# State-space convolution, expert and adapter low-rank updates, then a gated feed-forward block

A Trainium2 kernel in raw Bass, and a series of changes to it. Each change is traced through the code, then its result is given.

The first part builds convolution kernels from state-space parameters and then, in `phase_a`, walks 32 sequence positions in a software pipeline: PE does the convolution, base, expert and transpose matmuls, while ACT, DVE and Pool split, mask and gate, and SP moves rows. The same turns multiply the gate and up weights and part of the down weights by low-rank scales; the other down tiles follow. The second part takes 512 tokens per trip for 8 trips: x1 tiles are transposed through PSUM banks, projected with gathered adapter rows, and sent through the gated layers into `res`. Most matmul operands are kept as a high and a low part so that three matmul passes stand in for one full-precision product. Each engine has its own program, and only explicit semaphore counts order one engine or transfer against another; two-slot buffers are released by waits on the count of an earlier position.

## The inputs

The reference program's inputs, by name, type and shape:

~~~text
x: float32 [128, 32, 512]
itok_B_8_3872: int32 [128]
itok_B_6_15: int32 [128]
L0_cond_log_dt: float32 [32]
L0_cond_C: float32 [32, 64, 2]
L0_cond_log_A_real: float32 [32, 64]
L0_cond_A_imag: float32 [32, 64]
L0_cond_D: float32 [32]
L0_ffn_W_base: float32 [512, 512]
L0_ffn_b_base: float32 [512]
L0_ffn_W_gate: float32 [8, 512]
L0_ffn_W_thr: float32 [512]
L0_ffn_b_thr: float32 [1]
L0_ffn_A_w: float32 [8, 16, 512]
L0_ffn_B_w: float32 [8, 512, 16]
L1_cond_base_weight: float32 [512, 512]
L1_cond_base_bias: float32 [512]
L1_cond_lora_A_w: float32 [32, 16, 512]
L1_cond_lora_B_w: float32 [32, 512, 16]
L1_ffn_gate_w: float32 [1792, 512]
L1_ffn_gate_su: float32 [1792, 4]
L1_ffn_gate_sv: float32 [4, 512]
L1_ffn_up_w: float32 [1792, 512]
L1_ffn_up_su: float32 [1792, 4]
L1_ffn_up_sv: float32 [4, 512]
L1_ffn_down_w: float32 [512, 1792]
L1_ffn_down_su: float32 [512, 4]
L1_ffn_down_sv: float32 [4, 1792]
~~~

## The kernel

This version passes the check below. Parts that the changes do not touch are left out, as marked.

~~~python
from contextlib import ExitStack
import math
import concourse.bass as bass
from concourse import mybir
F32 = mybir.dt.float32
F32R = mybir.dt.float32r
I32 = mybir.dt.int32
U32 = mybir.dt.uint32
ALU = mybir.AluOpType
ACT = mybir.ActivationFunctionType
AX = mybir.AxisListType
P = 128
BATCH, SEQ, DIM = 128, 32, 512
KD = DIM // P
NSTATE = 64
KROW = 640
EXPERTS, RANK0 = 8, 16
AGW = EXPERTS * RANK0 + EXPERTS + 2
ADAPTERS, RANK1 = 32, 16
HID = 1792
CH = HID // P
LR = 4
GW = HID // KD
SC_MOV = (0, HID, 2 * HID)
SC_STAT = (2 * HID + DIM, 2 * HID + 2 * DIM, 2 * HID + 3 * DIM)
SC_ALL = 3 * HID + 3 * DIM
GT = 512
NG = BATCH * SEQ // GT
UT = 256
LA, LC = 16, 32
PH_S, PH_C, PH_Q, NPH = 0, LA + 2, 2 * LA + 2, 2 * LA + 2 + LC
NDEC = LA + LC
HQ = 16
LOG2E = 1.4426950408889634
MAGIC = 12582912.0
# ... lines 36 to 38 left out
HALF_TURN = 0.5 - 2.0**-24
PASSES = ((0, 0), (0, 1), (1, 0))
H_BANK = ((3, 0), (1, 2))
Z_BANK = (((3, 1), (0, 2)), ((2, 2), (3, 2)))
def wait(eng, sem, value):
    if isinstance(value, int) and value <= 0:
        return
    eng.wait_ge(sem, value)
def build(nc, t):
    ctx = ExitStack()
    with ctx:
        def sem(name):
            return ctx.enter_context(nc.semaphore(name))
        def sb(name, shape, dt=F32, scope=ctx):
            return scope.enter_context(nc.sbuf_tensor(name, shape, dt))
        def ps(name, shape, scope):
            return scope.enter_context(nc.psum_tensor(name, shape, F32))
# ... lines 56 to 63 left out
        idx_f = sb("idx_f", [P, 2 * NG])
        idx_u = sb("idx_u", [P, 2 * NG], U32)
        rowid = sb("rowid", [P, 1])
        a_raw = sb("a_raw", [P, DIM])
        b_raw = sb("b_raw", [P, DIM])
        sa = ExitStack()
        base_r = sb("base_r", [P, 2, KD, DIM], F32R, sa)
        ag_raw = sb("ag_raw", [P, KD, AGW], F32, sa)
        ag_r = sb("ag_r", [P, KD, 2, AGW], F32R, sa)
        ag_sum = sb("ag_sum", [P, AGW], F32, sa)
        moeb_raw = sb("moeb_raw", [P, DIM], F32, sa)
        moeb_r = sb("moeb_r", [P, 2, DIM], F32R, sa)
        mask = sb("mask", [P, DIM], F32, sa)
        bias0 = sb("bias0", [P, DIM], F32, sa)
        len_i = sb("len_i", [P, 1], I32, sa)
        len_f = sb("len_f", [P, 1], F32, sa)
        nbthr = sb("nbthr", [P, 2], F32, sa)
        xa = sb("xa", [P, 2, DIM], F32, sa)
        um = sb("um", [P, 2, KD, P], F32, sa)
        ut_r = sb("ut_r", [P, 2, 2, KD, P], F32R, sa)
        small = sb("small", [P, 2, 64], F32, sa)
        hw = sb("hw", [P, P], F32, sa)
        hwt_r = sb("hwt_r", [P, 2, 2, P], F32R, sa)
        scales_r = sb("scales_r", [P, SC_ALL], F32R, sa)
        mask_t = sb("mask_t", [P, KD, P], F32, sa)
        len_row = sb("len_row", [P, P], I32, sa)
        len_rowf = sb("len_rowf", [P, P], F32, sa)
        place = sb("place", [P, KD], F32, sa)
        s4 = ExitStack()
        pack = sb("pack", [P, 6, SEQ], F32, s4)
        mult = sb("mult", [P, NPH], F32, s4)
        offs = sb("offs", [P, 5], F32, s4)
        e_in = sb("e_in", [P, 2, SEQ], F32, s4)
# ... lines 97 to 206 left out
        w_done = sem("expert_weights")
        hw_done = sem("h_weighted")
        thw_done = sem("h_transposed")
        hwt_hi = sem("h_high")
        hwt_done = sem("h_split")
        base_done = sem("base_done")
        moe_done = sem("mixture_done")
        xb_done = sem("residual_and_bias")
        x1_done = sem("x1_made")
        xt_in = sem("x1_tile_in")
        res_in = sem("residual_in")
        out_made = sem("out_made")
        out_out = sem("out_stored")
        idx_ready = sem("row_indices")
        idx_step = sem("row_index_step")
        s_b1 = sem("block1_constants_in")
        a_in = sem("adapter_a_in")
        b_in = sem("adapter_b_in")
        proj_hi = sem("proj_high")
# ... lines 226 to 253 left out
        x1_d = nc.dram_tensor("x1_scratch", (BATCH, SEQ, DIM), F32, kind="Internal").ap()
        k_d = nc.dram_tensor("kernel_scratch", (SEQ, 2, KROW), F32, kind="Internal").ap()
# ... lines 256 to 264 left out
        def position(i, off):
            if isinstance(i, int):
                h = 2 * i + off
                return h, h % 2, h // 2
            return 2 * i + off, off % 2, i + off // 2
        def exists(h):
            return not isinstance(h, int) or 0 <= h < SEQ
        DOWN_TURNS = 4
        def down_tile(c):
            return 2 * KD * KD + c, 2, c, 0
        def phase_a(eng, turn):
            for h in range(-5, 2):
                turn(0, h, [])
            for m, first, end in ((1, 1, 5), (0, 5, 9), (None, 9, SEQ // 2 - 3)):
                with eng.Fori(first, end) as i:
                    for off in range(2):
                        turn(i, off, [] if m is None else
                             [(4 * (i - 1) + 2 * off + j, m, 2 * off + j, i - first) for j in range(2)])
            for n, h in enumerate(range(SEQ - 6, SEQ + 1)):
                turn(0, h, [down_tile(2 * n + j) for j in range(2)] if n < DOWN_TURNS else [])
        def at_chunk(c):
            return (c, c % 2, c // 2) if isinstance(c, int) else c
# ... lines 287 to 290 left out
        def _(sp):
# ... lines 292 to 301 left out
            sp.dma_start(bias0[:], t["b_base"].partition_broadcast(P)).then_inc(s_cst, 16)
            def load_x(i, off):
                h, slot, k = position(i, off)
                if exists(h):
                    wait(sp, um_done, h - 1)
                    sp.dma_start(xa[:, slot, :], x_t[bass.ds(h, 1)].rearrange("a p n -> p (a n)")
                                 ).then_inc(x_in[slot], 16)
            sp.dma_start(wstage[:], t["base_wt"].rearrange("(k p) n -> p k n", p=P)).then_inc(s_w0, 16)
            sp.dma_start(ag_raw[:], t["ag_wt"].rearrange("(k p) n -> p k n", p=P)).then_inc(s_w0b, 16)
            sp.dma_start(moeb_raw[:], t["moe_bt"]).then_inc(s_w0b, 16)
# ... lines 312 to 314 left out
            for q in range(4):
                sp.dma_start(scales_raw[32 * q:32 * q + LR, :], t["scales"]).then_inc(s_scl, 16)
            sp.dma_start(bias1[:], t["bias1_cols"]).then_inc(s_b1, 16)
            sp.dma_start(blockmask[:], t["blockmask"]).then_inc(s_b1, 16)
            sp.dma_start(idx_i[:], t["adapter_rows"]).then_inc(s_b1, 16)
            sp.dma_start(rowid[:], t["rank_rows"]).then_inc(s_b1, 16)
            sp.wait_ge(s_kz, 1)
            sp.dma_start(k_d[:, :, 0:P - 1], zeros[:, :, 0:P - 1]).then_inc(s_kout, 16)
            def store_kernels(j):
                sp.wait_ge(s_ks, j + 1)
                for part in range(2):
                    dst = bass.AP(tensor=k_d.tensor, offset=j * (SEQ // 2) * 2 * KROW + part * KROW + P - 1,
                                  ap=[[LC, LA], [2 * KROW, SEQ // 2], [1, LC]])
                    sp.dma_start(dst, k_r[:, part, j * SEQ // 2:(j + 1) * SEQ // 2, :].bitcast(F32)
                                 ).then_inc(s_kout, 16)
            store_kernels(0)
            sp.wait_ge(s_kout, 48)
            def load_toep(i, off):
                h, slot, k = position(i, off)
                if exists(h):
                    wait(sp, conv_done, h - 1)
                    src = bass.AP(tensor=k_d.tensor, offset=h * (2 * KROW), ap=[[1, P], [KROW, 2], [1, DIM]])
                    sp.dma_start(toep[:, slot, :, :].bitcast(F32), src).then_inc(toep_in[slot], 16)
            def load_xr(i, off):
                h, slot, k = position(i, off)
                if exists(h):
                    wait(sp, x1_done, h - 1)
                    sp.dma_start(xr[:, slot, :], x_d[:, bass.ds(h, 1), :].rearrange("b a d -> b (a d)")
                                 ).then_inc(xr_in[slot], 16)
            def store_x1(i, off):
                h, slot, k = position(i, off)
                if exists(h):
                    sp.wait_ge(x1_done, h + 1)
                    sp.dma_start(x1_d[:, bass.ds(h, 1), :].rearrange("b a d -> b (a d)"), x1t[:, slot, :]
                                 ).then_inc(x1_out[slot], 16)
            def turn(i, off, _):
                load_toep(i, off + 3)
                if isinstance(i, int) and off == -3:
                    store_kernels(1)
                    sp.wait_ge(s_kout, 80)
                if isinstance(i, int) and off == 0:
                    sp.wait_ge(s_wsp, 2)
                    sp.dma_start(wstage[:], t["proj_wt"].rearrange("(k p) n -> p k n", p=P)).then_inc(s_proj, 16)
                if not (isinstance(i, int) and 2 * i + off + 5 < 2):
                    load_x(i, off + 5)
                load_xr(i, off + 1)
                store_x1(i, off - 1)
            phase_a(sp, turn)
            for slot in range(2):
                sp.wait_ge(x1_out[slot], 16 * (SEQ // 2))
            def load_xt(g, u):
                s = 2 * g + u
                if u:
                    sp.wait_ge(full[1], 10 * g + 1)
                elif not isinstance(g, int) or g:
                    sp.wait_ge(full[1], 10 * g - 8)
                sp.dma_start(xt[:], x1_tok[bass.ds(s * UT, UT), :].rearrange("(t p) d -> p t d", p=P)
                             ).then_inc(xt_in, 16)
            def load_res(g):
                wait(sp, out_out, 16 * g)
                sp.dma_start(res[:], x1_tok[bass.ds(g * GT, GT), :].rearrange("(t p) d -> p t d", p=P)
                             ).then_inc(res_in, 16)
            def store_out(g):
                sp.wait_ge(out_made, g + 2)
                sp.dma_start(out_tok[bass.ds(g * GT, GT), :].rearrange("(t p) d -> p t d", p=P), res[:]
                             ).then_inc(out_out, 16)
            load_xt(0, 0)
            load_xt(0, 1)
            load_xt(1, 0)
            load_res(0)
            load_xt(1, 1)
            store_out(0)
            with sp.Fori(1, NG - 1) as g:
                load_xt(g + 1, 0)
                load_res(g)
                load_xt(g + 1, 1)
# ... lines 391 to 398 left out
        def _(pool):
            pool.memset(scales_raw[:, 0:SC_STAT[0]], 0.0).then_inc(s_zero, 1)
            pool.wait_ge(s_par, 48)
            pool.wait_ge(s_th, 1)
            def times(v, n0, n1, h0=0, h1=SEQ):
                return (v[:, h0:h1].unsqueeze(2).to_broadcast([P, h1 - h0, n1 - n0]),
                        mult[:, n0:n1].unsqueeze(1).to_broadcast([P, h1 - h0, n1 - n0]), ALU.mult)
# ... lines 406 to 417 left out
            CR, CA, CB, CC, CD = (cw[:, n, :] for n in range(5))
            ci, ea, ai = pack[:, 4, :], e_out[:, 0, :], pack[:, 2, :]
            pool.tensor_tensor(CA, ci, ai, ALU.mult)
            pool.tensor_tensor(CD, ci, ea, ALU.mult)
            pstep(pool.tensor_tensor(CR, pack[:, 3, :], pack[:, 5, :], ALU.mult))
            pool.tensor_tensor(CB, CR, ea, ALU.mult)
            pstep(pool.tensor_tensor(CC, CR, ai, ALU.mult))
            pool.tensor_tensor(CA, CA, CB, ALU.subtract)
            pstep(pool.tensor_tensor(CC, CC, CD, ALU.add))
            pool.tensor_tensor(GR, CA, INV2, ALU.mult)
            pool.tensor_tensor(GI, CC, INV2, ALU.mult).then_inc(s_g, 1)
            pool.wait_ge(s_dec, 1)
            pool.wait_ge(s_sin, SEQ // HQ)
            pool.tensor_tensor(decay[:, :, LA:NDEC], decay[:, :, LA:NDEC], trig[:, :, PH_Q:NPH], ALU.mult
                               ).then_inc(s_fac, 1)
            pool.memset(zeros[:], 0.0).then_inc(s_kz, 1)
            pool.wait_ge(s_mask, 1)
            def mask_x(i, off):
                h, slot, k = position(i, off)
                if exists(h):
                    wait(pool, ut_done, h - 1)
                    pool.wait_ge(x_in[slot], 16 * (k + 1))
                    pool.tensor_tensor(um[:, slot], xa[:, slot].rearrange("p (j b) -> p j b", b=P), mask_t[:],
                                       ALU.mult).then_inc(um_done, 1)
            mask_x(0, 0)
            mask_x(0, 1)
            pool.wait_ge(s_cst, 16 * 8)
            pieces = []
            for m in (1, 0, 2):
                nm, ns = (DIM, HID) if m == 2 else (HID, DIM)
                pieces += [(SC_MOV[m], nm, 32, 64), (SC_MOV[m], nm, 96, 128), (SC_STAT[m], ns, 64, 128)]
            def low_scales(n, masked):
                n0, width, p0, p1 = pieces[n]
                pool.wait_ge(s_thi, 3)
                wait(pool, s_tsp, n)
                pool.wait_ge(um_done, masked)
                whole = scales_raw[p0:p1, n0:n0 + width]
                part = scales_r[p0:p1, n0:n0 + width]
                pool.tensor_tensor(part, whole, part.bitcast(F32), ALU.subtract).then_inc(s_tsp, 1)
                pool.wait_ge(s_tsp, n + 1)
            def add_bias(i, off):
                h, slot, k = position(i, off)
                if exists(h):
                    pool.wait_ge(xr_in[slot], 16 * (k + 1))
                    pool.tensor_tensor(xr[:, slot, :], xr[:, slot, :], bias0[:], ALU.add).then_inc(xb_done, 1)
            def turn(i, off, _):
                early = isinstance(i, int) and 2 * i + off < 2
                if not (early and 2 * i + off + 4 < 2):
                    mask_x(i, off + 4)
                if early:
                    h = 2 * i + off
                    for n in [h + 5] if h < 1 else (6, 7, 8):
                        low_scales(n, max(2, h + 5))
                add_bias(i, off)
            phase_a(pool, turn)
            pool.wait_ge(idx_ready, 1)
            for s in range(2 * NG):
                g, u = divmod(s, 2)
                row = bass.IndirectOffsetOnAxis(ap=idx_u[:, s:s + 1], axis=0)
                if s:
                    pool.wait_ge(full[2], 10 * g + 1 if u else 10 * g - 8)
                pool.indirect_dma_start(a_raw[:], None, t["lora_a"], row).then_inc(a_in, 16)
                wait(pool, bg_split, s)
                pool.indirect_dma_start(b_raw[:], None, t["lora_b"], row).then_inc(b_in, 16)
        @block.scalar
        def _(act):
            def high(out, in_):
                return act.activation(out, in_, ACT.Copy)
            act.wait_ge(s_par, 48)
            act.wait_ge(s_w0, 16)
            act.wait_ge(s_scl, 64)
            act.dma_start(up_w[:], t["up_wt"].rearrange("(k p) i -> p k i", p=P)).then_inc(s_big[1], 16)
            def high_scales(n):
                act.wait_ge(s_scl, 64)
                n0, n1 = (0, *SC_MOV[1:], SC_ALL)[n:n + 2]
                high(scales_r[:, n0:n1], scales_raw[:, n0:n1]).then_inc(s_thi, 1)
            for q in range(SEQ // HQ):
                act.wait_ge(s_red, q + 1)
                hs = slice(q * HQ, (q + 1) * HQ)
                for n0, n1, bias in ((PH_S, PH_C, 0.0), (PH_C, PH_Q, offs[:, 4:5]), (PH_Q, NPH, offs[:, 3:4])):
                    last = act.activation(trig[:, hs, n0:n1], ph_t[:, hs, n0:n1], ACT.Sin,
                                          bias=bias, scale=2 * math.pi)
                last.then_inc(s_sin, 1)
                if q == 0:
# ... lines 502 to 506 left out
            for j in range(2):
                act.wait_ge(s_k, j + 1)
                high(k_r[:, 0, j * SEQ // 2:(j + 1) * SEQ // 2, :],
                     ps_k[j][0:LA, :].rearrange("a (h c) -> a h c", c=LC)).then_inc(s_kh, 1)
            def u_high(i, off):
                h, slot, k = position(i, off)
                if exists(h):
                    act.wait_ge(um_done, h + 1)
                    wait(act, conv_done, h - 1)
                    high(ut_r[:, slot, 0], um[:, slot]).then_inc(ut_hi, 1)
            u_high(0, 0)
            u_high(0, 1)
            act.wait_ge(s_w0, 16)
            high(base_r[:, 0], wstage[:]).then_inc(s_whi, 1)
            act.wait_ge(s_w0b, 32)
            high(ag_r[:, :, 0], ag_raw[:])
            high(moeb_r[:, 0], moeb_raw[:]).then_inc(s_whi, 1)
            def turn(i, off, tiles):
                h, slot, _ = position(i, off)
                p, pslot, _ = position(i, off - 1)
                if exists(p):
                    act.wait_ge(thw_done, p + 1)
                    wait(act, moe_done, p - 1)
                    high(hwt_r[:, pslot, 0], ps_th[:, 0:P]).then_inc(hwt_hi, 1)
                if not (isinstance(i, int) and 2 * i + off + 3 < 2):
                    u_high(i, off + 3)
                if exists(h):
                    act.wait_ge(ag_done, h + 1)
                    wait(act, hw_done, h)
                    act.activation(ag_sum[:], ps_s[:, AGW:2 * AGW], ACT.Copy).then_inc(ag_copied, 1)
                    sm = small[:, slot]
                    act.wait_ge(sh_done, h + 1)
                    act.activation(sm[:, 16:24], sm[:, 8:16], ACT.Exp, accum_out=sm[:, 1:2])
                    act.activation(sm[:, 2:3], ag_sum[:, EXPERTS * RANK0 + EXPERTS:EXPERTS * RANK0 + EXPERTS + 1],
                                   ACT.Exp, bias=nbthr[:, 1:2], scale=-1.0).then_inc(ex_done, 1)
                n, nslot, _ = position(i, off + 1)
                if exists(n):
                    act.wait_ge(ty_done, n + 1)
                    wait(act, base_done, n - 1)
                    high(yt_r[:, nslot, 0], ps_ty[:]).then_inc(yt_hi, 1)
                if isinstance(i, int) and -2 <= off <= 1:
                    k = off + 2
                    act.wait_ge(s_kout, 80)
                    act.dma_start(gate_w[:, k, :], t["gate_wt"][k * P:(k + 1) * P, :]).then_inc(s_big[0], 16)
                if tiles and tiles[0][1] == 1 and off == 0:
                    q = tiles[0][3]
                    act.wait_ge(s_tsp, 9)
                    act.dma_start(down_w[:, :, bass.ds(q * P, P)],
                                  t["down_wt"].rearrange("(c p) n -> p c n", p=P)[:, :, bass.ds(q * P, P)]
                                  ).then_inc(s_big[2], 16)
            phase_a(act, turn)
            act.wait_ge(s_proj, 16)
            act.wait_ge(base_done, SEQ)
            high(proj_r[:, 0], wstage[:]).then_inc(proj_hi, 1)
            def split_gu(c):
                c, slot, _ = at_chunk(c)
                high(gate_r[slot][:, 0], gate_w[:, :, bass.ds(c * P, P)]).then_inc(gate_hi, 1)
                high(up_r[slot][:, 0], up_w[:, :, bass.ds(c * P, P)]).then_inc(up_hi, 1)
            def unit_in(g, u):
                for j in range(2):
                    act.wait_ge(full[j], 10 * g + u + 1)
                    high(xt_r[u][:, 0, 2 * j:2 * j + 2, :], bank[j][:].rearrange("p (k n) -> p k n", k=2)
                         ).then_inc(xt_hi, 1)
                act.wait_ge(full[2], 10 * g + u + 1)
                high(at_r[:, 0], bank[2][:].rearrange("p (k n) -> p k n", k=KD)).then_inc(at_hi, 1)
# ... lines 572 to 577 left out
            def unit_h(g, u):
                act.wait_ge(hm_made, 2 * g + u + 1)
                high(hm_r[:, u, 0], hm[:]).then_inc(hm_hi, 1)
            def unit_z(g, u, j):
                b, n = Z_BANK[u][j]
                act.wait_ge(full[b], 10 * g + n + 1)
                for o in range(2):
                    k = 2 * j + o
                    last = act.activation(z_r[:, 0, k, u * UT:(u + 1) * UT], bank[b][:, o * UT:(o + 1) * UT],
                                          ACT.Identity, bias=bias1[:, k:k + 1])
                last.then_inc(z_hi, 1)
# ... lines 589 to 614 left out
            def unit_rest(g, mid=None):
                unit_b(g, 0)
                unit_h(g, 0)
                unit_in(g, 1)
                if mid:
                    mid()
                unit_z(g, 0, 0)
                unit_h(g, 1)
                unit_b(g, 1)
                unit_z(g, 0, 1)
                unit_z(g, 1, 0)
                unit_z(g, 1, 1)
# ... lines 627 to 633 left out
        def _(dve):
            def low(out, whole, high_):
                return dve.tensor_tensor(out, whole, high_.bitcast(F32), ALU.subtract)
            dve.sem_inc(mul_done, 1)
# ... lines 638 to 645 left out
            def expm1(n, x):
                T, K, R, H, PW = (v[:, 0:n] for v in (e_t, e_k, e_r, e_h, e_p))
# ... lines 648 to 672 left out
            for q in range(SEQ // HQ):
                hs = slice(q * HQ, (q + 1) * HQ)
                T, H, L = ph_t[:, hs], ph_h[:, hs], ph_l[:, hs]
# ... lines 676 to 733 left out
            def u_low(i, off):
                h, slot, k = position(i, off)
                if exists(h):
                    dve.wait_ge(ut_hi, h + 1)
                    low(ut_r[:, slot, 1], um[:, slot], ut_r[:, slot, 0]).then_inc(ut_done, 1)
            u_low(0, 0)
            u_low(0, 1)
            dve.wait_ge(s_whi, 1)
            low(base_r[:, 1], wstage[:], base_r[:, 0]).then_inc(s_wsp, 1)
            dve.wait_ge(s_whi, 2)
            low(ag_r[:, :, 1], ag_raw[:], ag_r[:, :, 0])
            low(moeb_r[:, 1], moeb_raw[:], moeb_r[:, 0]).then_inc(s_wsp, 1)
            dve.wait_ge(s_b1, 64)
            dve.tensor_copy(idx_f[:], idx_i[:]).then_inc(idx_step, 1)
            dve.wait_ge(idx_step, 1)
            dve.tensor_scalar(idx_f[:], idx_f[:], 0.0, float(ADAPTERS - 1), ALU.max, ALU.min).then_inc(idx_step, 1)
            dve.wait_ge(idx_step, 2)
            dve.tensor_scalar(idx_f[:], idx_f[:], float(RANK1), rowid[:, 0:1], ALU.mult, ALU.add
                              ).then_inc(idx_step, 1)
            dve.wait_ge(idx_step, 3)
            dve.tensor_copy(idx_u[:], idx_f[:]).then_inc(idx_ready, 1)
            def apply_scales(tile, banks=ps_w):
                n, m, a, q = tile
                _, _, w, width = tile_ops(m, a, q)
                dve.wait_ge(s_big[m], 16 if m == 1 else 64)
                dve.wait_ge(s_wfull, n + 1)
                dve.tensor_tensor(w, w, banks[a % 2][:, 0:width], ALU.mult).then_inc(s_wmul, 1)
            GS = 9
            def turn(i, off, tiles):
                h, slot, k = position(i, off)
                p, pslot, pk = position(i, off - 1)
                if exists(p):
                    dve.wait_ge(hwt_hi, p + 1)
                    low(hwt_r[:, pslot, 1], ps_th[:, 0:P], hwt_r[:, pslot, 0]).then_inc(hwt_done, 1)
                if exists(h):
                    sm = small[:, slot]
                    e0 = EXPERTS * RANK0
                    done = [0]
                    def gstep(ins):
                        done[0] += 1
                        ins.then_inc(g_step, 1)
                        dve.wait_ge(g_step, GS * h + done[0])
                    dve.wait_ge(ag_copied, h + 1)
                    gstep(dve.tensor_tensor(ag_sum[:], ag_sum[:], ps_s[:, 0:AGW], ALU.add))
                    gstep(dve.tensor_reduce(sm[:, 0:1], ag_sum[:, e0:e0 + EXPERTS], AX.X, ALU.max))
                    dve.tensor_scalar(sm[:, 8:16], ag_sum[:, e0:e0 + EXPERTS], sm[:, 0:1], None, ALU.subtract
                                      ).then_inc(sh_done, 1)
                if not (isinstance(i, int) and 2 * i + off + 3 < 2):
                    u_low(i, off + 3)
                if exists(h):
                    dve.wait_ge(ex_done, h + 1)
                    gstep(dve.tensor_scalar(sm[:, 2:3], sm[:, 2:3], 1.0, 8.0, ALU.add, ALU.mult))
                    gstep(dve.reciprocal(sm[:, 3:5], sm[:, 1:3]))
                    gstep(dve.tensor_scalar(sm[:, 24:32], sm[:, 16:24], sm[:, 3:4], sm[:, 4:5],
                                            ALU.mult, ALU.subtract))
                    gstep(dve.tensor_scalar(sm[:, 24:32], sm[:, 24:32], 0.0, None, ALU.max))
                    gstep(dve.tensor_reduce(sm[:, 5:6], sm[:, 24:32], AX.X, ALU.add))
                    gstep(dve.scalar_tensor_tensor(sm[:, 5:6], sm[:, 5:6], 0.0, sm[:, 5:6],
                                                   ALU.is_equal, ALU.add))
                    gstep(dve.reciprocal(sm[:, 6:7], sm[:, 5:6]))
                    assert done[0] == GS
                    dve.tensor_scalar(sm[:, 32:40], sm[:, 24:32], sm[:, 6:7], 2.0, ALU.mult, ALU.mult
                                      ).then_inc(w_done, 1)
                    dve.wait_ge(w_done, h + 1)
                    dve.tensor_tensor(hw[:].rearrange("p (e r) -> p e r", r=RANK0),
                                      ag_sum[:, 0:e0].rearrange("p (e r) -> p e r", r=RANK0),
                                      sm[:, 32:40].unsqueeze(2).to_broadcast([P, EXPERTS, RANK0]), ALU.mult
                                      ).then_inc(hw_done, 1)
                n, nslot, _ = position(i, off + 1)
                if exists(n):
                    dve.wait_ge(yt_hi, n + 1)
                    low(yt_r[:, nslot, 1], ps_ty[:], yt_r[:, nslot, 0]).then_inc(yt_done, 1)
                if exists(p):
                    dve.wait_ge(moe_done, p + 1)
                    dve.wait_ge(xb_done, p + 1)
                    wait(dve, x1_out[pslot], 16 * pk)
                    dve.tensor_tensor(x1t[:, pslot, :], ps_b[pslot][:], xr[:, pslot, :], ALU.add
                                      ).then_inc(x1_done, 1)
                if tiles:
                    apply_scales(tiles[0])
                if tiles:
                    apply_scales(tiles[1])
                v, vslot, _ = position(i, off + 2)
                if exists(v):
                    dve.wait_ge(conv_done, v + 1)
                    wait(dve, ty_done, v)
                    dve.tensor_tensor(ym[:], ps_y[:], mask[:], ALU.mult).then_inc(ym_done, 1)
            phase_a(dve, turn)
            for c in range(2 * DOWN_TURNS, CH):
                apply_scales(down_tile(c), free_banks)
            dve.wait_ge(proj_hi, 1)
            low(proj_r[:, 1], wstage[:], proj_r[:, 0]).then_inc(proj_split, 1)
            def split_gu(c, n):
                c, slot, _ = at_chunk(c)
                dve.wait_ge(gate_hi, n + 1)
                low(gate_r[slot][:, 1], gate_w[:, :, bass.ds(c * P, P)], gate_r[slot][:, 0]).then_inc(gate_split, 1)
                dve.wait_ge(up_hi, n + 1)
                low(up_r[slot][:, 1], up_w[:, :, bass.ds(c * P, P)], up_r[slot][:, 0]).then_inc(up_split, 1)
            def unit_in(g, u):
                s = 2 * g + u
                for j in range(2):
                    dve.wait_ge(xt_hi, 2 * s + j + 1)
                    low(xt_r[u][:, 1, 2 * j:2 * j + 2, :], bank[j][:].rearrange("p (k n) -> p k n", k=2),
                        xt_r[u][:, 0, 2 * j:2 * j + 2, :]).then_inc(xt_split, 1)
                dve.wait_ge(at_hi, s + 1)
                low(at_r[:, 1], bank[2][:].rearrange("p (k n) -> p k n", k=KD), at_r[:, 0]).then_inc(at_split, 1)
            def unit_b(g, u):
                s = 2 * g + u
                dve.wait_ge(bg_hi, s + 1)
                low(bg_r[:, 1], b_raw[:], bg_r[:, 0]).then_inc(bg_split, 1)
            def unit_h(g, u):
                b, n = H_BANK[u]
                dve.wait_ge(full[b], 10 * g + n + 1)
                dve.tensor_tensor(hm[:], bank[b][:, 0:UT], blockmask[:], ALU.mult).then_inc(hm_made, 1)
                dve.wait_ge(hm_hi, 2 * g + u + 1)
                low(hm_r[:, u, 1], hm[:], hm_r[:, u, 0]).then_inc(hm_split, 1)
            def unit_z(g, u, j):
                b, n = Z_BANK[u][j]
                dve.wait_ge(z_hi, 4 * g + 2 * u + j + 1)
                for o in range(2):
                    k = 2 * j + o
                    last = dve.scalar_tensor_tensor(z_r[:, 1, k, u * UT:(u + 1) * UT],
                                                    bank[b][:, o * UT:(o + 1) * UT], bias1[:, k:k + 1],
                                                    z_r[:, 0, k, u * UT:(u + 1) * UT].bitcast(F32),
                                                    ALU.add, ALU.subtract)
                last.then_inc(z_split, 1)
            def chunk(g, c, nxt, mid=None):
# ... lines 861 to 871 left out
                dve.wait_ge(act_hi, n + 1)
                low(act_r[slot][:, 1], act32[:], act_r[slot][:, 0]).then_inc(act_split, 1)
                if nxt is not None:
                    split_gu(nxt, n + 2)
# ... lines 876 to 880 left out
            def evacuate(g):
                dve.wait_ge(down_done, CH * (g + 1) + 2)
                dve.wait_ge(res_in, 16 * (g + 1))
                for n in range(GT // P):
                    last = dve.tensor_tensor(res[:, n, :], acc[n][:], res[:, n, :], ALU.add)
                last.then_inc(out_made, 1)
            def unit_rest(g, mid=None):
                unit_b(g, 0)
                unit_h(g, 0)
                unit_in(g, 1)
                if mid:
                    mid()
                unit_z(g, 0, 0)
                unit_h(g, 1)
                unit_b(g, 1)
                unit_z(g, 0, 1)
                unit_z(g, 1, 0)
                unit_z(g, 1, 1)
# ... lines 899 to 902 left out
                if last:
                    chunk(g, CH - 2, None)
                    chunk(g, CH - 1, None)
                    evacuate_last()
                    return
                chunk(g, CH - 2, 0)
                chunk(g, CH - 1, 1, mid=lambda: unit_in(g + 1, 0))
                unit_rest(g + 1)
                evacuate(g)
            unit_in(0, 0)
            unit_rest(0, lambda: (split_gu(0, 0), split_gu(1, 1)))
            with dve.Fori(0, NG - 1) as g:
                group(g, False)
            group(NG - 1, True)
        @block.tensor
        def _(pe):
            pe.sem_inc(down_done, 2)
            pe.sem_inc(s_wmul, 2)
            def split3(out, w, x, start=True, stop=True):
                n, total = 0, len(w) * len(PASSES)
# ... lines 923 to 926 left out
                return last
            def keep_busy(bank_, n):
                for _ in range(n):
                    pe.transpose(bank_[:, 0:P], ident[:], ident[:])
# ... lines 931 to 934 left out
            for j in range(2):
                pe.matmul(ps_k[j][0:LA, :], ident[0:1, 0:LA], dpad[:, j * DIM:(j + 1) * DIM], start=True, stop=False)
                for hh in range(SEQ // 2):
                    h = j * SEQ // 2 + hh
                    last = pe.matmul(ps_k[j][0:LA, hh * LC:(hh + 1) * LC], pfac[:, h, :], decay[:, h, LA:NDEC],
                                     start=False, stop=hh == SEQ // 2 - 1)
                last.then_inc(s_k, 1)
            def scale_tile(tile, banks=ps_w):
                n, m, a, q = tile
                lhs, rhs, _, width = tile_ops(m, a, q)
                pe.wait_ge(s_tsp, (6, 3, 9)[m])
                pe.wait_ge(s_wmul, n + 1)
                pe.matmul(banks[a % 2][:, 0:width], lhs, rhs, start=True, stop=True).then_inc(s_wfull, 1)
            keep_busy(ps_w[0], 24)
            def turn(i, off, tiles):
                h, slot, k = position(i, off)
                p, pslot, _ = position(i, off - 1)
                n, nslot, _ = position(i, off + 1)
                v, vslot, vk = position(i, off + 2)
                yt = [[yt_r[:, slot, part, j, :] for part in range(2)] for j in range(KD)]
                if exists(h):
                    if isinstance(h, int) and h == 0:
                        pe.wait_ge(s_wsp, 2)
                    pe.wait_ge(yt_done, h + 1)
                    wait(pe, hw_done, h)
                    for j in range(KD):
                        pe.matmul(ps_s[:, 0:2 * AGW], yt[j][0], ag_r[:, j].rearrange("p s n -> p (s n)"),
                                  start=j == 0, stop=False)
                        last = pe.matmul(ps_s[:, 0:AGW], yt[j][1], ag_r[:, j, 0], start=False, stop=j == KD - 1)
                    last.then_inc(ag_done, 1)
                    wait(pe, x1_done, h - 1)
                    base = [[base_r[:, part, j, :] for part in range(2)] for j in range(KD)]
                    split3(ps_b[slot][:], yt[0:2], base[0:2], stop=False)
                if exists(p):
                    pe.wait_ge(hwt_done, p + 1)
                    split3(ps_b[pslot][:], [[hwt_r[:, pslot, part, :] for part in range(2)]],
                           [[moeb_r[:, part, :] for part in range(2)]], start=False).then_inc(moe_done, 1)
                if tiles:
                    scale_tile(tiles[0])
                if exists(n):
                    pe.wait_ge(ym_done, n + 1)
                    wait(pe, yt_done, n)
                    for j in range(KD):
                        last = pe.transpose(ps_ty[:, j, :], ym[:, j * P:(j + 1) * P], ident[:])
                    last.then_inc(ty_done, 1)
                if exists(h):
                    split3(ps_b[slot][:], yt[2:4], base[2:4], start=False, stop=False).then_inc(base_done, 1)
                if tiles:
                    scale_tile(tiles[1])
                if exists(v):
                    pe.wait_ge(ut_done, v + 1)
                    pe.wait_ge(toep_in[vslot], 16 * (vk + 1))
                    wait(pe, ym_done, v)
                    for j in range(KD):
                        last = split3(ps_y[:, j * P:DIM], [[ut_r[:, vslot, part, j, :] for part in range(2)]],
                                      [[toep[:, vslot, part, 0:DIM - j * P] for part in range(2)]],
                                      start=j == 0, stop=j == KD - 1)
                    last.then_inc(conv_done, 1)
                if exists(h):
                    pe.wait_ge(hw_done, h + 1)
                    wait(pe, hwt_done, h)
                    pe.transpose(ps_th[:, 0:P], hw[:], ident[:]).then_inc(thw_done, 1)
            phase_a(pe, turn)
            for c in range(2 * DOWN_TURNS, CH):
                scale_tile(down_tile(c), free_banks)
            def unit_in(g, u):
                s = 2 * g + u
                pe.wait_ge(xt_in, 16 * (s + 1))
                for j in range(2):
                    if u:
                        pe.wait_ge(xt_split, 4 * g + 1 + j)
                    elif j == 0:
                        wait(pe, silu_done, CH * g - 1)
                    else:
                        wait(pe, mul_done, CH * g)
                    for kk in range(2):
                        k = 2 * j + kk
                        for tt in range(2):
                            last = pe.transpose(bank[j][:, kk * UT + tt * P:kk * UT + (tt + 1) * P],
                                                xt[:, tt, k * P:(k + 1) * P], ident[:])
                    last.then_inc(full[j], 1)
                pe.wait_ge(a_in, 16 * (s + 1))
                if u:
                    pe.wait_ge(at_split, 2 * g + 1)
                else:
                    wait(pe, silu_done, CH * g)
                for k in range(KD):
                    last = pe.transpose(bank[2][:, k * P:(k + 1) * P], a_raw[:, k * P:(k + 1) * P], ident[:])
                last.then_inc(full[2], 1)
            def unit_h(g, u):
                b, _ = H_BANK[u]
                pe.wait_ge(xt_split, 4 * g + 2 * u + 2)
                pe.wait_ge(at_split, 2 * g + u + 1)
                if not u:
                    wait(pe, mul_done, CH * g + 1)
                split3(bank[b][:, 0:UT], [[at_r[:, part, k, :] for part in range(2)] for k in range(KD)],
                       [[xt_r[u][:, part, k, :] for part in range(2)] for k in range(KD)]).then_inc(full[b], 1)
            def unit_z(g, u, j):
                b, _ = Z_BANK[u][j]
                if (u, j) == (0, 0):
                    pe.wait_ge(hm_made, 2 * g + 1)
                elif (u, j) == (0, 1):
                    pe.wait_ge(xt_split, 4 * g + 3)
                elif (u, j) == (1, 0):
                    pe.wait_ge(at_split, 2 * g + 2)
                else:
                    pe.wait_ge(z_split, 4 * g + 1)
                for o in range(2):
                    c = 2 * j + o
                    out = bank[b][:, o * UT:(o + 1) * UT]
                    split3(out, [[proj_r[:, part, k, c * P:(c + 1) * P] for part in range(2)] for k in range(KD)],
                           [[xt_r[u][:, part, k, :] for part in range(2)] for k in range(KD)], stop=False)
                    if j == 0 and o == 0:
                        pe.wait_ge(hm_split, 2 * g + u + 1)
                        pe.wait_ge(bg_split, 2 * g + u + 1)
                    last = split3(out, [[bg_r[:, part, c * P:(c + 1) * P] for part in range(2)]],
                                  [[hm_r[:, u, part, :] for part in range(2)]], start=False)
                last.then_inc(full[b], 1)
            def gate_up(g, c):
# ... lines 1054 to 1056 left out
                for w, split, b, before in ((gate_r, gate_split, 2 * slot, silu_done),
# ... lines 1058 to 1069 left out
                    else:
                        pe.wait_ge(before, n - 1 if before is silu_done else n)
                    last = split3(bank[b][:], [[w[slot][:, part, k, :] for part in range(2)] for k in range(KD)], z)
                    last.then_inc(full[b], 1)
# ... lines 1074 to 1103 left out
                    return
                unit_in(g + 1, 0)
                down(g, CH - 2)
                unit_rest(g + 1)
                down(g, CH - 1)
            def unit_rest(g):
                unit_h(g, 0)
                unit_in(g, 1)
                if isinstance(g, int) and g == 0:
                    pe.wait_ge(proj_split, 1)
                unit_z(g, 0, 0)
                unit_h(g, 1)
                unit_z(g, 0, 1)
                unit_z(g, 1, 0)
                unit_z(g, 1, 1)
            keep_busy(ps_th, 20)
            unit_in(0, 0)
            unit_rest(0)
            with pe.Fori(0, NG - 1) as g:
                group(g, False)
            group(NG - 1, True)
def kernel(**inputs):
    import numpy as np
    import concourse.bacc as bacc
    from concourse.bass_utils import run_bass_kernel_spmd
    a = {k: np.asarray(v) for k, v in inputs.items()}
    def con(v):
        return np.ascontiguousarray(v)
# ... lines 1132 to 1184 left out
    for name, v in data.items():
        v = np.ascontiguousarray(v)
        arrays[f"in_{name}"] = v
        t[name] = nc.dram_tensor(f"in_{name}", v.shape, mybir.dt.from_np(v.dtype), kind="ExternalInput").ap()
    t["out"] = nc.dram_tensor("out_x", (BATCH, SEQ, DIM), F32, kind="ExternalOutput").ap()
# ... lines 1190 to 1193 left out
~~~

## The check

Each version is built for the chip and then run in the instruction-level simulator with its race detector on. The run must end, and the outputs must be finite and agree with the reference within bounds. A version can fail by a data race (a PSUM bank conflict among them), a semaphore race, a deadlock, NaN or inf, wrong values, a read of memory that it has not written, or a refusal by the build. The simulator fills memory that was never written with NaN and refuses most reads of bytes that still belong to an earlier tile.

## Change 1, to the kernel above

This one passes the check and is taken as given; a later change starts from it.

~~~diff
--- before.py
+++ after.py
@@ -70,7 +70,6 @@
         base_r = sb("base_r", [P, 2, KD, DIM], F32R, sa)
         ag_raw = sb("ag_raw", [P, KD, AGW], F32, sa)
         ag_r = sb("ag_r", [P, KD, 2, AGW], F32R, sa)
-        ag_sum = sb("ag_sum", [P, AGW], F32, sa)
         moeb_raw = sb("moeb_raw", [P, DIM], F32, sa)
         moeb_r = sb("moeb_r", [P, 2, DIM], F32R, sa)
         mask = sb("mask", [P, DIM], F32, sa)
@@ -84,6 +83,7 @@
         small = sb("small", [P, 2, 64], F32, sa)
         hw = sb("hw", [P, P], F32, sa)
         hwt_r = sb("hwt_r", [P, 2, 2, P], F32R, sa)
+        ag_sum = sb("ag_sum", [P, AGW], F32, sa)
         scales_r = sb("scales_r", [P, SC_ALL], F32R, sa)
         mask_t = sb("mask_t", [P, KD, P], F32, sa)
         len_row = sb("len_row", [P, P], I32, sa)
@@ -213,6 +213,7 @@
         moe_done = sem("mixture_done")
         xb_done = sem("residual_and_bias")
         x1_done = sem("x1_made")
+        xt_first = sem("first_x1_tile_in")
         xt_in = sem("x1_tile_in")
         res_in = sem("residual_in")
         out_made = sem("out_made")
@@ -358,8 +359,26 @@
                 if not (isinstance(i, int) and 2 * i + off + 5 < 2):
                     load_x(i, off + 5)
                 load_xr(i, off + 1)
-                store_x1(i, off - 1)
+                if not (isinstance(i, int) and off >= SEQ - 1):
+                    store_x1(i, off - 1)
             phase_a(sp, turn)
+            per = P // SEQ
+            sp.wait_ge(x1_out[0], 16 * (SEQ // 2 - 1))
+            sp.wait_ge(x1_out[1], 16 * (SEQ // 2 - 1))
+            sp.wait_ge(ym_done, SEQ)
+            sp.wait_ge(xb_done, SEQ)
+            sp.wait_ge(ex_done, SEQ)
+            for k in range(per):
+                src = x1_d[0:2 * per].rearrange("(t k) h d -> k h t d", k=per)
+                sp.dma_start(xt[k * SEQ:(k + 1) * SEQ - 2, :, :], src[k, 0:SEQ - 2]).then_inc(xt_first, 16)
+            for h in (SEQ - 2, SEQ - 1):
+                sp.wait_ge(x1_done, h + 1)
+                for tt in range(2):
+                    rows = bass.AP(tensor=xt[:].tensor, offset=h * 2 * DIM + tt * DIM,
+                                   ap=[[SEQ * 2 * DIM, per], [1, DIM]])
+                    sp.dma_start(rows, x1t[tt * per:(tt + 1) * per, h % 2, :]).then_inc(xt_first, 16)
+            store_x1(0, SEQ - 2)
+            store_x1(0, SEQ - 1)
             for slot in range(2):
                 sp.wait_ge(x1_out[slot], 16 * (SEQ // 2))
             def load_xt(g, u):
@@ -378,7 +397,6 @@
                 sp.wait_ge(out_made, g + 2)
                 sp.dma_start(out_tok[bass.ds(g * GT, GT), :].rearrange("(t p) d -> p t d", p=P), res[:]
                              ).then_inc(out_out, 16)
-            load_xt(0, 0)
             load_xt(0, 1)
             load_xt(1, 0)
             load_res(0)
@@ -821,8 +839,6 @@
             phase_a(dve, turn)
             for c in range(2 * DOWN_TURNS, CH):
                 apply_scales(down_tile(c), free_banks)
-            dve.wait_ge(proj_hi, 1)
-            low(proj_r[:, 1], wstage[:], proj_r[:, 0]).then_inc(proj_split, 1)
             def split_gu(c, n):
                 c, slot, _ = at_chunk(c)
                 dve.wait_ge(gate_hi, n + 1)
@@ -909,7 +925,10 @@
                 chunk(g, CH - 1, 1, mid=lambda: unit_in(g + 1, 0))
                 unit_rest(g + 1)
                 evacuate(g)
+            dve.wait_ge(proj_hi, 1)
+            low(proj_r[:, 1, 0:2], wstage[:, 0:2], proj_r[:, 0, 0:2]).then_inc(proj_split, 1)
             unit_in(0, 0)
+            low(proj_r[:, 1, 2:4], wstage[:, 2:4], proj_r[:, 0, 2:4]).then_inc(proj_split, 1)
             unit_rest(0, lambda: (split_gu(0, 0), split_gu(1, 1)))
             with dve.Fori(0, NG - 1) as g:
                 group(g, False)
@@ -945,7 +964,7 @@
                 pe.wait_ge(s_tsp, (6, 3, 9)[m])
                 pe.wait_ge(s_wmul, n + 1)
                 pe.matmul(banks[a % 2][:, 0:width], lhs, rhs, start=True, stop=True).then_inc(s_wfull, 1)
-            keep_busy(ps_w[0], 24)
+            keep_busy(ps_w[0], 52)
             def turn(i, off, tiles):
                 h, slot, k = position(i, off)
                 p, pslot, _ = position(i, off - 1)
@@ -997,9 +1016,13 @@
             phase_a(pe, turn)
             for c in range(2 * DOWN_TURNS, CH):
                 scale_tile(down_tile(c), free_banks)
+                keep_busy(ps_th, 3)
             def unit_in(g, u):
                 s = 2 * g + u
-                pe.wait_ge(xt_in, 16 * (s + 1))
+                if isinstance(s, int) and s == 0:
+                    pe.wait_ge(xt_first, 16 * (P // SEQ + 4))
+                else:
+                    pe.wait_ge(xt_in, 16 * s)
                 for j in range(2):
                     if u:
                         pe.wait_ge(xt_split, 4 * g + 1 + j)
@@ -1110,13 +1133,12 @@
                 unit_h(g, 0)
                 unit_in(g, 1)
                 if isinstance(g, int) and g == 0:
-                    pe.wait_ge(proj_split, 1)
+                    pe.wait_ge(proj_split, 2)
                 unit_z(g, 0, 0)
                 unit_h(g, 1)
                 unit_z(g, 0, 1)
                 unit_z(g, 1, 0)
                 unit_z(g, 1, 1)
-            keep_busy(ps_th, 20)
             unit_in(0, 0)
             unit_rest(0)
             with pe.Fori(0, NG - 1) as g:
~~~

## Change 2, on top of change 1

~~~diff
--- before.py
+++ after.py
@@ -397,6 +397,7 @@
                 sp.wait_ge(out_made, g + 2)
                 sp.dma_start(out_tok[bass.ds(g * GT, GT), :].rearrange("(t p) d -> p t d", p=P), res[:]
                              ).then_inc(out_out, 16)
+            load_xt(0, 0)
             load_xt(0, 1)
             load_xt(1, 0)
             load_res(0)
@@ -839,6 +840,8 @@
             phase_a(dve, turn)
             for c in range(2 * DOWN_TURNS, CH):
                 apply_scales(down_tile(c), free_banks)
+            dve.wait_ge(proj_hi, 1)
+            low(proj_r[:, 1], wstage[:], proj_r[:, 0]).then_inc(proj_split, 1)
             def split_gu(c, n):
                 c, slot, _ = at_chunk(c)
                 dve.wait_ge(gate_hi, n + 1)
~~~

The change issues `load_xt(0, 0)` again after the directly assembled first tile, and restores the full-width low split of `proj_r` ahead of the two half-width ones. Two things are to be checked: whether `xt_in` at `16 * s` means that the tile `unit_in` is about to transpose has landed, and whether `proj_split` at 2 means that all writes to `proj_r[:, 1]` are over.

`load_xt(0, 0)` takes neither branch of `load_xt` and adds 16 to `xt_in`; `load_xt(0, 1)` then makes 32. `unit_in(0, 1)` has `s` equal to 1 and waits for 16, which the extra copy of tile 0 supplies, so tile 1 need not have landed. The extra write to `xt` also has no order against the transposes of `unit_in(0, 0)`.

`proj_split` now receives three increments: full width, planes 0:2, planes 2:4. At 2 the last may be outstanding. On DVE the full-width `low` writes `proj_r[:, 1]`, and the next one writes `proj_r[:, 1, 0:2]` again. Between them stands only `dve.wait_ge(proj_hi, 1)`, already met. The Trainium skill's VectorE page says that the drain between two DVE instructions is no data-visibility fence, so these writes are unordered.

This pair needs no transfer issued after `phase_a`, whereas `load_xt(0, 0)` waits for `x1_out[1]` at 256, a store issued behind eight `xt_first` transfers; so `proj_r` can be met first. Both subtractions produce equal bytes, so this overlap alone would not harm a chip, but it is a data race.

Verdict: it fails with a data race.

Result: the version failed with a data race.

~~~text
RaceCondition: Single-core race (core 0)
WRITE(proj_r) without proper synchronization with prior op WRITE(proj_r) which is DVE instruction #682, but this WRITE is only synchronized with DVE instructions through #679.
Prior Instruction I-2409 : DVE TensorTensor wait:S[proj_high]>=1 out=[dt.float32r@proj_r_set+2048:[[4096, 128], [1, 2048]]] in=[dt.float32@wstage_set:[[2048, 128], [1, 2048]], dt.float32@proj_r_set:[[4096, 128], [1, 2048]]] op=AluOpType.subtract  update:S[proj_split]++1
Current Instruction I-2411 : DVE TensorTensor wait:S[proj_high]>=1 out=[dt.float32r@proj_r_set+2048:[[4096, 128], [1, 1024]]] in=[dt.float32@wstage_set:[[2048, 128], [1, 1024]], dt.float32@proj_r_set:[[4096, 128], [1, 1024]]] op=AluOpType.subtract  update:S[proj_split]++1
~~~

## Change 3, to the kernel above

This one passes the check and is taken as given; a later change starts from it.

~~~diff
--- before.py
+++ after.py
@@ -70,7 +70,6 @@
         base_r = sb("base_r", [P, 2, KD, DIM], F32R, sa)
         ag_raw = sb("ag_raw", [P, KD, AGW], F32, sa)
         ag_r = sb("ag_r", [P, KD, 2, AGW], F32R, sa)
-        ag_sum = sb("ag_sum", [P, AGW], F32, sa)
         moeb_raw = sb("moeb_raw", [P, DIM], F32, sa)
         moeb_r = sb("moeb_r", [P, 2, DIM], F32R, sa)
         mask = sb("mask", [P, DIM], F32, sa)
@@ -84,6 +83,7 @@
         small = sb("small", [P, 2, 64], F32, sa)
         hw = sb("hw", [P, P], F32, sa)
         hwt_r = sb("hwt_r", [P, 2, 2, P], F32R, sa)
+        ag_sum = sb("ag_sum", [P, AGW], F32, sa)
         scales_r = sb("scales_r", [P, SC_ALL], F32R, sa)
         mask_t = sb("mask_t", [P, KD, P], F32, sa)
         len_row = sb("len_row", [P, P], I32, sa)
@@ -213,6 +213,7 @@
         moe_done = sem("mixture_done")
         xb_done = sem("residual_and_bias")
         x1_done = sem("x1_made")
+        xt_first = sem("first_x1_tile_in")
         xt_in = sem("x1_tile_in")
         res_in = sem("residual_in")
         out_made = sem("out_made")
@@ -358,8 +359,23 @@
                 if not (isinstance(i, int) and 2 * i + off + 5 < 2):
                     load_x(i, off + 5)
                 load_xr(i, off + 1)
-                store_x1(i, off - 1)
+                if not (isinstance(i, int) and off == SEQ):
+                    store_x1(i, off - 1)
             phase_a(sp, turn)
+            per = P // SEQ
+            sp.wait_ge(x1_out[0], 16 * (SEQ // 2))
+            sp.wait_ge(x1_out[1], 16 * (SEQ // 2 - 1))
+            sp.wait_ge(ym_done, SEQ)
+            sp.wait_ge(xb_done, SEQ)
+            for k in range(per):
+                src = x1_d[0:2 * per].rearrange("(t k) h d -> k h t d", k=per)
+                sp.dma_start(xt[k * SEQ:(k + 1) * SEQ - 1, :, :], src[k, 0:SEQ - 1]).then_inc(xt_first, 16)
+            sp.wait_ge(x1_done, SEQ)
+            for tt in range(2):
+                last_rows = bass.AP(tensor=xt[:].tensor, offset=(SEQ - 1) * 2 * DIM + tt * DIM,
+                                    ap=[[SEQ * 2 * DIM, per], [1, DIM]])
+                sp.dma_start(last_rows, x1t[tt * per:(tt + 1) * per, (SEQ - 1) % 2, :]).then_inc(xt_first, 16)
+            store_x1(0, SEQ - 1)
             for slot in range(2):
                 sp.wait_ge(x1_out[slot], 16 * (SEQ // 2))
             def load_xt(g, u):
@@ -378,7 +394,6 @@
                 sp.wait_ge(out_made, g + 2)
                 sp.dma_start(out_tok[bass.ds(g * GT, GT), :].rearrange("(t p) d -> p t d", p=P), res[:]
                              ).then_inc(out_out, 16)
-            load_xt(0, 0)
             load_xt(0, 1)
             load_xt(1, 0)
             load_res(0)
@@ -999,7 +1014,10 @@
                 scale_tile(down_tile(c), free_banks)
             def unit_in(g, u):
                 s = 2 * g + u
-                pe.wait_ge(xt_in, 16 * (s + 1))
+                if isinstance(s, int) and s == 0:
+                    pe.wait_ge(xt_first, 16 * (P // SEQ + 2))
+                else:
+                    pe.wait_ge(xt_in, 16 * s)
                 for j in range(2):
                     if u:
                         pe.wait_ge(xt_split, 4 * g + 1 + j)
~~~

## Change 4, to the kernel above

~~~diff
--- before.py
+++ after.py
@@ -489,7 +489,7 @@
             act.dma_start(up_w[:], t["up_wt"].rearrange("(k p) i -> p k i", p=P)).then_inc(s_big[1], 16)
             def high_scales(n):
                 act.wait_ge(s_scl, 64)
-                n0, n1 = (0, *SC_MOV[1:], SC_ALL)[n:n + 2]
+                n0, n1 = ((SC_MOV[1], SC_MOV[2]), (SC_MOV[0], SC_MOV[1]), (SC_MOV[2], SC_ALL))[n]
                 high(scales_r[:, n0:n1], scales_raw[:, n0:n1]).then_inc(s_thi, 1)
             for q in range(SEQ // HQ):
                 act.wait_ge(s_red, q + 1)
@@ -544,11 +544,13 @@
                     act.wait_ge(ty_done, n + 1)
                     wait(act, base_done, n - 1)
                     high(yt_r[:, nslot, 0], ps_ty[:]).then_inc(yt_hi, 1)
-                if isinstance(i, int) and -2 <= off <= 1:
-                    k = off + 2
+                if tiles and off == 0 and tiles[0][1] == 1:
+                    q = tiles[0][3]
                     act.wait_ge(s_kout, 80)
-                    act.dma_start(gate_w[:, k, :], t["gate_wt"][k * P:(k + 1) * P, :]).then_inc(s_big[0], 16)
-                if tiles and tiles[0][1] == 1 and off == 0:
+                    act.dma_start(gate_w[:, bass.ds(q, 1), :],
+                                  t["gate_wt"].rearrange("(k p) i -> p k i", p=P)[:, bass.ds(q, 1), :]
+                                  ).then_inc(s_big[0], 16)
+                if tiles and off == 0 and tiles[0][1] == 0:
                     q = tiles[0][3]
                     act.wait_ge(s_tsp, 9)
                     act.dma_start(down_w[:, :, bass.ds(q * P, P)],
~~~

The change reorders the column ranges that `high_scales` converts, and moves the `gate_w` and `down_w` loads into the loops that scale the preceding matrix. Two things are to be checked: whether `s_thi` at each of its waits still covers the `scales_r` columns read next, and whether `s_big[0]` and `s_big[2]` reach 64 without a cycle before `apply_scales` needs those weights.

`high_scales` now converts columns 1792–3584, 0–1792 and 3584–6912 for n = 0, 1, 2; before, the first two were exchanged. Each call still adds 1 to `s_thi`. `low_scales` has `pool.wait_ge(s_thi, 3)` for all nine pieces, whichever columns a piece covers, so the whole width is converted before the first subtraction. PE's `scale_tile` reads `scales_r` behind `s_tsp` at 3, 6 or 9, counts that only those subtractions raise. No wait can see the exchange.

`phase_a` gives m = 1 tiles for i = 1 to 4 and m = 0 tiles for i = 5 to 8, with `tiles[0][3]` running 0 to 3 and `off == 0` once per trip. Four transfers of 16 bring `s_big[0]` to 64 from turns 2 to 8, and four more bring `s_big[2]` to 64 from turns 10 to 16. DVE asks for 64 from turns 10 and 26 respectively.

ACT's own waits look back: `s_kout` reaches 80 from SP's turn −3, `s_tsp` reaches 9 in Pool's turn 1. Being issued later on ACT, the loads keep every earlier ACT wait ahead of them, and no cycle arises.

Verdict: it passes the check.

Result: the version passed the check.

## Change 5, on top of change 3

~~~diff
--- before.py
+++ after.py
@@ -394,6 +394,7 @@
                 sp.wait_ge(out_made, g + 2)
                 sp.dma_start(out_tok[bass.ds(g * GT, GT), :].rearrange("(t p) d -> p t d", p=P), res[:]
                              ).then_inc(out_out, 16)
+            load_xt(0, 0)
             load_xt(0, 1)
             load_xt(1, 0)
             load_res(0)
~~~

The change issues `load_xt(0, 0)` again, ahead of `load_xt(0, 1)`, while the first tile is still assembled through the `xt_first` transfers. Two things are to be checked: whether the added write to `xt` is ordered against the transposes of `unit_in(0, 0)`, and whether `xt_in` at `16 * s` means that the tile for step `s` has landed.

`load_xt(0, 0)` runs with g = 0 and u = 0: `if u` is false and so is `not isinstance(g, int) or g`, so it has no wait of its own. SP has passed `x1_out` at 256 in both slots, which reports stored rows. PE's `unit_in(0, 0)` reads `xt` in eight transposes, released by `xt_first` at 96, the six transfers issued before. PE raises `full[1]` only after the last of them, and the first SP line to ask for it is in `load_xt(0, 1)`. The added write and those reads of `xt` are joined by no semaphore: a data race.

The added copy carries the same tokens, batch `4 * t + k` at partition `32 * k + h`, so rewriting them would not by itself change a value on a chip.

`xt_in` holds a second fault. The extra copy makes it 16 and `load_xt(0, 1)` makes it 32, yet `unit_in(0, 1)` waits for 16 and may transpose tile 0 as tile 1. It is met later, because `load_xt(0, 1)` waits for `full[1]` at 1 and PE reaches `unit_in(0, 1)` after `unit_in(0, 0)`.

Verdict: it fails with a data race.

Result: the version failed with a data race.

~~~text
RaceCondition: Single-core race (core 0)
WRITE(xt) without proper synchronization with prior op READ(xt) which is PE instruction #1431, but this WRITE is only synchronized with PE instructions through #1404. The current op is SDMA packets on HWDGE queue of SP (qSPDynamicHW) engines 0,1,2,3,4,5,6,7,8,9,10,11,12,13,14,15 (#162 on engine 0).
Prior Instruction I-3764 :  PE Matmult wait:S[first_x1_tile_in]>=96 out=[dt.float32@bank0_set:[[512, 128], [1, 128]]] in=[dt.float32@ident_set:[[128, 128], [1, 128]], dt.float32@xt_set:[[1024, 128], [1, 128]]] start_tensor_calc=True stop_tensor_calc=True is_transpose=True tile_size=(128, 128) tile_position=(0, 0) 
[cut]
~~~
